# A change to a kernel

A Trainium2 kernel in raw Bass. Each change is traced through the code before it is run; then its result is given, and at the end why.

## The inputs

From the reference program:

~~~python
kernel_name = 'mk_cond_resid_d4_seqx_r4_97d714'
~~~

The reference program's inputs, by name, type and shape:

~~~text
x: float32 [2, 1024, 256]
cond_8: float32 [2, 8]
L0_cond_skill_gate: float32 [8, 256, 1024]
L0_cond_skill_up: float32 [8, 256, 1024]
L0_cond_skill_down: float32 [8, 1024, 256]
L0_cond_shared_gate: float32 [256, 1024]
L0_cond_shared_up: float32 [256, 1024]
L0_cond_shared_down: float32 [1024, 256]
L1_cond_W_base: float32 [256, 256]
L1_cond_b_base: float32 [256]
L1_cond_As: float32 [8, 16, 256]
L1_cond_Bs: float32 [8, 256, 16]
L2_cond_weight: float32 [8, 256, 256]
L2_cond_mask: float32 [256, 256]
L2_cond_bias: float32 [256]
L3_cond_weight: float32 [8, 256, 256]
L3_cond_mask: float32 [256, 256]
L3_cond_bias: float32 [256]
~~~

## The kernel

This version passes the check below. Lines that stand in the diff are not repeated here, as marked.

~~~python
from contextlib import ExitStack
import concourse.bass as bass
import concourse.mybir as mybir
# ... lines 4 to 9 stand in the diff
AX = mybir.AxisListType
BATCHES = 2
TOKENS = 1024
HID = 256
INNER = 1024
EXPERTS = 8
GROUPS = 8
# ... lines 17 to 22 stand in the diff
HALVES = TOKENS // TN
CPE = INNER // P
SHARED = EXPERTS
JOBS = 1 + TOP_K
# ... lines 27 to 32 stand in the diff
                                  mix2, mask2, mix3, mask3, biases, outT):
    with ExitStack() as ctx:
        def sb(name, shape, dt=F32):
            return ctx.enter_context(nc.sbuf_tensor(name, shape, dt))
        def bank(name):
# ... lines 38 to 43 stand in the diff
        gu_raw = sb("gu_raw", [P, 2, GU])
        gu_high = sb("gu_high", [P, 2, GU], F32R)
        gu_low = sb("gu_low", [P, 2, GU], F32R)
        dn_raw = sb("dn_raw", [P, 2, HID])
        dn_high = sb("dn_high", [P, 2, HID], F32R)
        dn_low = sb("dn_low", [P, 2, HID], F32R)
        gelu = sb("gelu", [P, HALVES, TN])
# ... lines 51 to 56 stand in the diff
        pick = sb("pick", [P, BATCHES, EXPERTS], U32)
        pick_safe = sb("pick_safe", [P, BATCHES, EXPERTS], U32)
        neg_max = sb("neg_max", [P, BATCHES])
        prob = sb("prob", [P, BATCHES, EXPERTS])
        prob_sum = sb("prob_sum", [P, BATCHES])
        top_w = sb("top_w", [P, BATCHES, TOP_K])
        top_scaled = sb("top_scaled", [P, BATCHES, TOP_K])
        pair_weight = sb("pair_weight", [P, BATCHES * PAIRS])
# ... lines 65 to 72 stand in the diff
        m3 = sb("m3", [P, KT, HID])
# ... lines 74 to 87 stand in the diff
        acc = [[bank(f"acc{k}_{t}") for t in range(HALVES)] for k in range(KT)]
# ... lines 89 to 105 stand in the diff
        gul_done = sem("gul_done")
        dnh_done = sem("dnh_done")
        dnl_done = sem("dnl_done")
        gate_done = sem("gate_done")
        up_done = sem("up_done")
        gelu_done = sem("gelu_done")
        h_done = sem("h_done")
        hh_done = sem("hh_done")
        hl_done = sem("hl_done")
        down_done = sem("down_done")
        pool_step = sem("pool_step")
        la_done = sem("la_done")
        base_done = sem("base_done")
# ... lines 119 to 132 stand in the diff
            def load(slot, expert, chunk, turn):
                if turn is not None:
                    sp.wait_ge(guh_done, 2 * turn - 1 + slot)
                    sp.wait_ge(gul_done, 2 * turn - 1 + slot)
                sp.dma_start(gu_raw[:, slot, :], w_gate_up[expert, chunk]).then_inc(gu_in[slot], 16)
                if turn is not None:
                    sp.wait_ge(dnh_done, 2 * turn - 1 + slot)
                    sp.wait_ge(dnl_done, 2 * turn - 1 + slot)
                sp.dma_start(dn_raw[:, slot, :], w_down[expert, chunk]).then_inc(dn_in[slot], 16)
            load(0, SHARED, 0, None)
            load(1, SHARED, 1, None)
            for t in range(HALVES):
# ... lines 145 to 154 stand in the diff
                for j in range(b == 0, JOBS):
                    if j == 0:
                        expert = SHARED
                    else:
                        expert = sp.value_load(pick_safe[0:1, b, j - 1:j], min_val=0, max_val=EXPERTS - 1)
                    first = b * PAIRS + j * PPE
# ... lines 161 to 166 stand in the diff
            def step(ins):
                nonlocal steps
# ... lines 169 to 174 stand in the diff
                                        base=k * P, pattern=[[-1, HID]], channel_multiplier=1))
            pool.wait_ge(cond_in, 16)
            pool.wait_ge(lora_w_in, 16 * BATCHES)
            pool.wait_ge(small_in, 16 * 6)
            step(pool.tensor_scalar(lora_w2[:], lora_w[:], LORA_SCALING, 0.0, ALU.mult, ALU.add))
            for b in range(BATCHES):
                pool.tensor_scalar(la_w[:, b, :], la[:], lora_w2[:, b:b + 1], 0.0, ALU.mult, ALU.add
                                   ).then_inc(la_done, 1)
            pool.tensor_tensor(base[:], base[:], eye[:], ALU.add).then_inc(base_done, 1)
            for mix, mask, out, arrived in ((g2, m2, a2, mix2_in), (g3, m3, r3, mix3_in)):
                pool.wait_ge(arrived, 16)
                for b in range(BATCHES):
                    dst = out[:, b].rearrange("p k n -> p (k n)")
                    step(pool.tensor_scalar(dst, mix[:, 0, :], logits[:, b, 0:1], 0.0, ALU.mult, ALU.add))
                    for g in range(1, GROUPS):
                        step(pool.tensor_scalar(term[:], mix[:, g, :], logits[:, b, g:g + 1], 0.0, ALU.mult, ALU.add))
# ... lines 191 to 214 stand in the diff
                         x[:, b, :, t * TN:(t + 1) * TN]).then_inc(xh_done, 1)
            def split_gate_up(slot, c, turn):
                act.wait_ge(gu_in[slot], 16 * turn + 16)
                if not isinstance(c, int) or c >= 2:
                    act.wait_ge(up_done, 2 * c - 2)
                act.copy(gu_high[:, slot, :], gu_raw[:, slot, :]).then_inc(guh_done, 1)
            def split_down(slot, c, turn):
                act.wait_ge(dn_in[slot], 16 * turn + 16)
                if not isinstance(c, int) or c >= 2:
                    act.wait_ge(down_done, 2 * c - 2)
                act.copy(dn_high[:, slot, :], dn_raw[:, slot, :]).then_inc(dnh_done, 1)
            def gelu_step(s, t, early=False):
                act.wait_ge(gate_done, s + 1)
                if not early:
                    act.wait_ge(h_done, s - 1)
                act.activation(gelu[:, t, :], gate[t][:], ACT.Gelu_apprx_tanh).then_inc(gelu_done, 1)
            def hidden_high(s, slot, t, early=False):
                act.wait_ge(h_done, s + 1)
                if not early:
                    act.wait_ge(down_done, s - 3)
                act.copy(h_high[:, slot, t, :], hidden[:, t, :]).then_inc(hh_done, 1)
            def chunk(c, slot, turn, last=False, early=False, before=None, after=None):
                if before:
                    before(0)
                gelu_step(2 * c, 0, early and c == 0)
                if not last:
                    split_gate_up(1 - slot, c + 1, turn + slot)
                hidden_high(2 * c, slot, 0, early)
                if after:
                    after(0)
                if before:
                    before(1)
                gelu_step(2 * c + 1, 1, early and c == 0)
                split_down(slot, c, turn)
                hidden_high(2 * c + 1, slot, 1, early)
                if after:
                    after(1)
            def x1_high(b, t):
                for k in range(KT):
                    act.wait_ge(x1_done, 1 + k + KT * (t + HALVES * b))
                    act.copy(x_high[:, b, k, t * TN:(t + 1) * TN],
                             x[:, b, k, t * TN:(t + 1) * TN]).then_inc(x1h_done, 1)
            def finish(b):
                for t in range(HALVES):
                    for k in range(KT):
                        n = k + KT * (t + HALVES * b)
                        act.wait_ge(final_mm, n + 1)
                        if b > 0:
# ... lines 263 to 283 stand in the diff
            for b in range(1, BATCHES):
                p0 = b * PAIRS
                chunk(2 * p0, 0, p0, after=lambda t: x1_high(b - 1, t))
                chunk(2 * p0 + 1, 1, p0)
                finish(b - 1)
                with act.Fori(p0 + 1, p0 + PAIRS - 1) as p:
                    chunk(2 * p, 0, p)
                    chunk(2 * p + 1, 1, p)
            chunk(BATCHES * CHUNKS - 2, 0, BATCHES * PAIRS - 1)
            chunk(BATCHES * CHUNKS - 1, 1, BATCHES * PAIRS - 1, last=True)
            for t in range(HALVES):
                x1_high(BATCHES - 1, t)
            finish(BATCHES - 1)
        @block.vector
        def _(dve):
            steps = 0
            def step(ins):
                nonlocal steps
                steps += 1
# ... lines 303 to 309 stand in the diff
            def split_gate_up(slot, c):
                dve.wait_ge(guh_done, c + 1)
                if not isinstance(c, int) or c >= 2:
                    dve.wait_ge(up_done, 2 * c - 2)
                dve.tensor_tensor(gu_low[:, slot, :], gu_raw[:, slot, :], gu_high[:, slot, :].bitcast(F32),
                                  ALU.subtract).then_inc(gul_done, 1)
            def split_down(slot, c):
                dve.wait_ge(dnh_done, c + 1)
                if not isinstance(c, int) or c >= 2:
                    dve.wait_ge(down_done, 2 * c - 2)
                dve.tensor_tensor(dn_low[:, slot, :], dn_raw[:, slot, :], dn_high[:, slot, :].bitcast(F32),
                                  ALU.subtract).then_inc(dnl_done, 1)
            def hidden_step(s, t, p, early=False):
                dve.wait_ge(gelu_done, s + 1)
                dve.wait_ge(up_done, s + 1)
                if not early:
                    dve.wait_ge(hl_done, s - 1)
                dve.scalar_tensor_tensor(hidden[:, t, :], gelu[:, t, :], pair_weight[:, bass.ds(p, 1)],
                                         up[t][:], ALU.mult, ALU.mult).then_inc(h_done, 1)
            def hidden_low(s, slot, t, early=False):
                dve.wait_ge(hh_done, s + 1)
                if not early:
                    dve.wait_ge(down_done, s - 3)
                dve.tensor_tensor(h_low[:, slot, t, :], hidden[:, t, :], h_high[:, slot, t, :].bitcast(F32),
                                  ALU.subtract).then_inc(hl_done, 1)
            def chunk(c, slot, p, last=False, early=False, before=None, after=None):
                if before:
                    before(0)
                hidden_step(2 * c, 0, p, early and c == 0)
                if not last:
                    split_gate_up(1 - slot, c + 1)
                hidden_low(2 * c, slot, 0, early)
                if after:
                    after(0)
                if before:
                    before(1)
                hidden_step(2 * c + 1, 1, p, early and c == 0)
                split_down(slot, c)
                hidden_low(2 * c + 1, slot, 1, early)
                if after:
# ... lines 350 to 356 stand in the diff
                for k in range(KT):
                    dve.wait_ge(x1h_done, 1 + k + KT * (t + HALVES * b))
# ... lines 359 to 367 stand in the diff
            dve.wait_ge(top_done, BATCHES)
            dve.tensor_scalar(neg_max[:], top[:, :, 0], -1.0, None, ALU.mult).then_inc(neg_done, 1)
            for b in range(BATCHES):
# ... lines 371 to 418 stand in the diff
            for b in range(1, BATCHES):
                p0 = b * PAIRS
                chunk(2 * p0, 0, p0, after=lambda t: x1(b - 1, t))
                chunk(2 * p0 + 1, 1, p0)
                with dve.Fori(p0 + 1, p0 + PAIRS - 1) as p:
                    chunk(2 * p, 0, p)
                    chunk(2 * p + 1, 1, p)
            chunk(BATCHES * CHUNKS - 2, 0, BATCHES * PAIRS - 1)
            chunk(BATCHES * CHUNKS - 1, 1, BATCHES * PAIRS - 1, last=True)
            for t in range(HALVES):
                x1(BATCHES - 1, t)
        @block.tensor
        def _(pe):
            def three_passes(out, parts, start, stop):
                n = len(parts)
                for i, (w_high, w_low, v_high, v_low) in enumerate(parts):
                    pe.matmul(out, w_high, v_high, start=start and i == 0, stop=False)
                    pe.matmul(out, w_high, v_low, start=False, stop=False)
                    ins = pe.matmul(out, w_low, v_high, start=False, stop=stop and i == n - 1)
                return ins
            def gate_up(c, t, slot, b, early=False):
                s = 2 * c + t
                if t == 0:
                    pe.wait_ge(guh_done, c + 1)
                    pe.wait_ge(gul_done, c + 1)
                if not early:
                    pe.wait_ge(h_done, s - 1)
                for j, (out, done) in enumerate(((gate[t], gate_done), (up[t], up_done))):
                    parts = []
                    for k in range(KT):
                        w = slice((j * KT + k) * P, (j * KT + k + 1) * P)
                        v = slice(t * TN, (t + 1) * TN)
                        parts.append((gu_high[:, slot, w], gu_low[:, slot, w], x_high[:, b, k, v], x_low[:, b, k, v]))
                    three_passes(out[:], parts, True, True).then_inc(done, 1)
            def down(c, t, slot, first=False, last=False):
                s = 2 * c + t
                pe.wait_ge(dnl_done, c + 1)
                pe.wait_ge(hh_done, s + 1)
                pe.wait_ge(hl_done, s + 1)
                for m in range(KT):
                    w = slice(m * P, (m + 1) * P)
                    ins = three_passes(acc[m][t][:], [(dn_high[:, slot, w], dn_low[:, slot, w],
# ... lines 461 to 467 stand in the diff
                    for m in range(KT):
                        w = slice(m * P, (m + 1) * P)
                        three_passes(acc[m][t][:], [(fold_high[:, b, k, w], fold_low[:, b, k, w],
                                                     x_high[:, b, k, v], x_low[:, b, k, v]) for k in range(KT)],
                                     True, True).then_inc(final_mm, 1)
            def pair(p, b):
                for slot in range(2):
                    for t in range(HALVES):
                        gate_up(2 * p + slot, t, slot, b)
# ... lines 477 to 510 stand in the diff
            with pe.Fori(1, FOLD_PAIR) as p:
                pair(p, 0)
            for n, (slot, t) in enumerate(((0, 0), (0, 1), (1, 0), (1, 1))):
                c = 2 * FOLD_PAIR + slot
                fold_products(n + 1, 2 * c + t, t)
                down(c - 1, t, 1 - slot)
                pe.wait_ge(fold_out, BATCHES * (n + 1))
                gate_up(c, t, slot, 0)
            with pe.Fori(FOLD_PAIR + 1, PAIRS) as p:
# ... lines 520 to 526 stand in the diff
                for t in range(HALVES):
                    gate_up(c + 1, t, 1, b)
                final(b - 1)
# ... lines 530 to 539 stand in the diff
           L0_cond_shared_up, L0_cond_shared_down, L1_cond_W_base, L1_cond_b_base, L1_cond_As, L1_cond_Bs,
           L2_cond_weight, L2_cond_mask, L2_cond_bias, L3_cond_weight, L3_cond_mask, L3_cond_bias):
    import numpy as np
    import concourse.bacc as bacc
    from concourse.bass_utils import run_bass_kernel_spmd
    def experts(skill, shared):
        return np.concatenate([np.asarray(skill), np.asarray(shared)[None]])
    def feature_rows(a):
        return np.swapaxes(a.reshape(*a.shape[:-2], KT, P, a.shape[-1]), -3, -2)
    def chunks(w):
        return feature_rows(w).reshape(EXPERTS + 1, P, KT, CPE, P).transpose(0, 3, 1, 2, 4)
    gates = chunks(experts(L0_cond_skill_gate, L0_cond_shared_gate))
    ups = chunks(experts(L0_cond_skill_up, L0_cond_shared_up))
    gate_up = np.stack([gates, ups], axis=3).reshape(EXPERTS + 1, CPE, P, GU)
    down = experts(L0_cond_skill_down, L0_cond_shared_down).reshape(EXPERTS + 1, CPE, P, HID)
    xT = feature_rows(np.asarray(x).transpose(0, 2, 1)).reshape(BATCHES, P, KT, HALVES, TN).transpose(0, 3, 1, 2, 4)
    def groups_rows(w):
        return feature_rows(np.asarray(w)).transpose(1, 0, 2, 3).reshape(P, GROUPS, KT * HID)
    arrays = {
        "xT": xT,
        "cond": np.asarray(cond_8),
        "w_gate_up": gate_up,
        "w_down": down,
        "w_base": feature_rows(np.asarray(L1_cond_W_base)),
        "lora_a": np.asarray(L1_cond_As).reshape(EXPERTS * RANK, HID),
        "lora_b": np.asarray(L1_cond_Bs).transpose(0, 2, 1).reshape(EXPERTS * RANK, HID),
        "mix2": groups_rows(L2_cond_weight),
# ... lines 567 to 574 stand in the diff
    for name, a in arrays.items():
        sent[name] = np.ascontiguousarray(a)
        args.append(nc.dram_tensor(name, a.shape, mybir.dt.from_np(a.dtype), kind="ExternalInput").ap())
    args.append(nc.dram_tensor("outT", _OUT, F32, kind="ExternalOutput").ap())
    bass_moe_lora_masked_mixtures(nc, *args)
    got = run_bass_kernel_spmd(nc, [sent], core_ids=[0]).results[0]["outT"]
    return got.reshape(BATCHES, HID, TOKENS).transpose(0, 2, 1)
~~~

## The check

Each version is built for the chip and then run in the instruction-level simulator with its race detector on. The run must end, and the outputs must be finite and agree with the reference within bounds. A version can fail by a data race, a semaphore race, a deadlock, NaN or inf, wrong values, a read of memory that it has not written, or a refusal by the build. The simulator fills memory that was never written with NaN and refuses most reads of bytes that still belong to an earlier tile.

## Change 1, to the kernel above

~~~diff
--- before.py
+++ after.py
@@ -4,6 +4,7 @@
 P = 128
 F32 = mybir.dt.float32
 F32R = mybir.dt.float32r
+BF16 = mybir.dt.bfloat16
 U32 = mybir.dt.uint32
 ALU = mybir.AluOpType
 ACT = mybir.ActivationFunctionType
@@ -17,6 +18,7 @@
 RANK = 16
 TOP_K = 2
 MOE_LAYERS = 12
+OPERANDS = 8
 LORA_SCALING = 32.0 / RANK
 KT = HID // P
 TN = 512
@@ -27,6 +29,7 @@
 CHUNKS = JOBS * CPE
 PAIRS = CHUNKS // 2
 PPE = CPE // 2
+WARM_UP = 12
 FOLD_PAIR = 8
 GU = 2 * KT * P
 def bass_moe_lora_masked_mixtures(nc, xT, cond, w_gate_up, w_down, w_base, lora_a, lora_b,
@@ -38,6 +41,10 @@
             return ctx.enter_context(nc.psum_tensor(name, [P, TN], F32))
         def sem(name):
             return ctx.enter_context(nc.semaphore(name))
+        def halves(name, shape):
+            return sb(name + "_high", shape, F32R), sb(name + "_low", shape, F32R)
+        def parts(name, shape):
+            return sb(name, shape), *halves(name, shape)
         x = sb("x", [P, BATCHES, KT, TOKENS])
         x_high = sb("x_high", [P, BATCHES, KT, TOKENS], F32R)
         x_low = sb("x_low", [P, BATCHES, KT, TOKENS], F32R)
@@ -51,6 +58,7 @@
         hidden = sb("hidden", [P, HALVES, TN])
         h_high = sb("h_high", [P, 2, HALVES, TN], F32R)
         h_low = sb("h_low", [P, 2, HALVES, TN], F32R)
+        zeros = sb("zeros", [P, P + TN], BF16)
         y = sb("y", [P, KT, TOKENS])
         logits = sb("logits", [P, BATCHES, EXPERTS])
         top = sb("top", [P, BATCHES, EXPERTS])
@@ -65,8 +73,8 @@
         lora_w = sb("lora_w", [P, BATCHES])
         lora_w2 = sb("lora_w2", [P, BATCHES])
         la = sb("la", [P, HID])
-        la_w = sb("la_w", [P, BATCHES, HID])
-        lb = sb("lb", [P, HID])
+        la_w, la_w_high, la_w_low = parts("la_w", [P, BATCHES, HID])
+        lb, lb_high, lb_low = parts("lb", [P, HID])
         eye = sb("eye", [P, KT, HID])
         base = sb("base", [P, KT, HID])
         m2 = sb("m2", [P, KT, HID])
@@ -74,14 +82,14 @@
         g2 = sb("g2", [P, GROUPS, KT * HID])
         g3 = sb("g3", [P, GROUPS, KT * HID])
         term = sb("term", [P, KT * HID])
-        bias = sb("bias", [P, 3, KT])
-        a1 = sb("a1", [P, BATCHES, KT, HID])
-        a2 = sb("a2", [P, BATCHES, KT, HID])
-        r3 = sb("r3", [P, BATCHES, KT, HID])
-        r23 = sb("r23", [P, BATCHES, KT, HID])
-        fold = sb("fold", [P, BATCHES, KT, HID])
-        fold_high = sb("fold_high", [P, BATCHES, KT, HID], F32R)
-        fold_low = sb("fold_low", [P, BATCHES, KT, HID], F32R)
+        bias, bias_high, bias_low = parts("bias", [P, KT, 4])
+        square = [P, BATCHES, KT, HID]
+        a2, a2_high, a2_low = parts("a2", square)
+        r3, r3_high, r3_low = parts("r3", square)
+        product = sb("product", square)
+        a1_high, a1_low = halves("a1", square)
+        r23_high, r23_low = halves("r23", square)
+        fold_high, fold_low = halves("fold", square)
         bias_out = sb("bias_out", [P, BATCHES, KT])
         gate = [bank(f"gate{i}") for i in range(HALVES)]
         up = [bank(f"up{i}") for i in range(HALVES)]
@@ -89,17 +97,22 @@
         cond_in = sem("cond_in")
         lora_w_in = sem("lora_w_in")
         x_in = [[sem(f"x_in{b}_{t}") for t in range(HALVES)] for b in range(BATCHES)]
+        x_first_in = [sem(f"x_first_in{k}") for k in range(KT)]
         gu_in = [sem(f"gu_in{i}") for i in range(2)]
         dn_in = [sem(f"dn_in{i}") for i in range(2)]
         mix2_in = sem("mix2_in")
         mix3_in = sem("mix3_in")
         small_in = sem("small_in")
+        zeros_done = sem("zeros_done")
+        weights_filled = sem("weights_filled")
         top_done = sem("top_done")
         pick_found = sem("pick_found")
         pick_done = sem("pick_done")
         neg_done = sem("neg_done")
         exp_done = sem("exp_done")
         route_step = sem("route_step")
+        xh_first = sem("xh_first")
+        xl_first = sem("xl_first")
         xh_done = sem("xh_done")
         xl_done = sem("xl_done")
         guh_done = sem("guh_done")
@@ -119,14 +132,15 @@
         mixes_done = sem("mixes_done")
         fold_mm = sem("fold_mm")
         fold_out = sem("fold_out")
-        foldh_done = sem("foldh_done")
-        foldl_done = sem("foldl_done")
+        operand_high = sem("operand_high")
+        operand_low = sem("operand_low")
         x1_done = sem("x1_done")
         x1h_done = sem("x1h_done")
         x1l_done = sem("x1l_done")
         final_mm = sem("final_mm")
         final_out = sem("final_out")
         stored = sem("stored")
+        last_stored = sem("last_stored")
         block = ctx.enter_context(nc.Block())
         @block.sync
         def _(sp):
@@ -145,10 +159,12 @@
                 sp.dma_start(x[:, 1, :, t * TN:(t + 1) * TN], xT[1, t]).then_inc(x_in[1][t], 16)
             for dst, src in ((la, lora_a), (lb, lora_b), (base, w_base), (m2, mask2), (m3, mask3), (bias, biases)):
                 sp.dma_start(dst[:], src).then_inc(small_in, 16)
-            with sp.Fori(1, PPE) as p:
+            load(0, SHARED, 2, 1)
+            load(1, SHARED, 3, 1)
+            sp.dma_start(g2[:, :, :], mix2).then_inc(mix2_in, 16)
+            with sp.Fori(2, PPE) as p:
                 load(0, SHARED, 2 * p, p)
                 load(1, SHARED, 2 * p + 1, p)
-            sp.dma_start(g2[:, :, :], mix2).then_inc(mix2_in, 16)
             sp.dma_start(g3[:, :, :], mix3).then_inc(mix3_in, 16)
             sp.wait_ge(pick_done, 1)
             for b in range(BATCHES):
@@ -161,6 +177,13 @@
                     with sp.Fori(0, PPE) as p:
                         load(0, expert, 2 * p, p + first)
                         load(1, expert, 2 * p + 1, p + first)
+            b = BATCHES - 1
+            for n in range(KT * HALVES):
+                t, k = n // KT, n % KT
+                sp.wait_ge(final_out, 1 + n + KT * HALVES * b)
+                sp.dma_start(outT[b, k, :, t * TN:(t + 1) * TN], y[:, k, t * TN:(t + 1) * TN]
+                             ).then_inc(last_stored, 16)
+            sp.wait_ge(last_stored, 16 * HALVES * KT)
         @block.gpsimd
         def _(pool):
             steps = 0
@@ -169,6 +192,10 @@
                 steps += 1
                 ins.then_inc(pool_step, 1)
                 pool.wait_ge(pool_step, steps)
+            for b in range(BATCHES):
+                pool.dma_start(lora_w[:, b:b + 1],
+                               cond[b].unsqueeze(1).to_broadcast([EXPERTS, RANK])
+                               ).then_inc(lora_w_in, 16)
             step(pool.memset(eye[:], 0.0))
             for k in range(KT):
                 step(pool.affine_select(out=eye[:, k, :], in_=eye[:, k, :], compare_op=ALU.not_equal, fill=1.0,
@@ -191,24 +218,23 @@
                         step(pool.tensor_tensor(dst, dst, term[:], ALU.add))
                     step(pool.tensor_tensor(out[:, b], out[:, b], mask[:], ALU.mult))
                     pool.tensor_tensor(out[:, b], out[:, b], eye[:], ALU.add).then_inc(mixes_done, 1)
-            for b in range(BATCHES):
+            for b in range(BATCHES - 1):
                 for t in range(HALVES):
                     for k in range(KT):
                         pool.wait_ge(final_out, 1 + k + KT * (t + HALVES * b))
                         pool.dma_start(outT[b, k, :, t * TN:(t + 1) * TN],
                                        y[:, k, t * TN:(t + 1) * TN]).then_inc(stored, 16)
-            pool.wait_ge(stored, 16 * BATCHES * HALVES * KT)
+            pool.wait_ge(stored, 16 * (BATCHES - 1) * HALVES * KT)
         @block.scalar
         def _(act):
             act.dma_start(logits[:].rearrange("p b e -> p (b e)"),
                           cond.rearrange("b e -> (b e)").unsqueeze(0).to_broadcast([P, BATCHES * EXPERTS])
                           ).then_inc(cond_in, 16)
-            for t in range(HALVES):
-                act.dma_start(x[:, 0, :, t * TN:(t + 1) * TN], xT[0, t]).then_inc(x_in[0][t], 16)
-            for b in range(BATCHES):
-                act.dma_start(lora_w[:, b:b + 1],
-                              cond[b].unsqueeze(1).to_broadcast([EXPERTS, RANK])
-                              ).then_inc(lora_w_in, 16)
+            for k in range(KT):
+                act.dma_start(x[:, 0, k, 0:TN], xT[0, 0, :, k, :]).then_inc(x_first_in[k], 16)
+            act.dma_start(x[:, 0, :, TN:], xT[0, 1]).then_inc(x_in[0][1], 16)
+            def operand(high, whole):
+                act.copy(high[:], whole[:]).then_inc(operand_high, 1)
             def split_x_high(b, t):
                 act.wait_ge(x_in[b][t], 16)
                 act.copy(x_high[:, b, :, t * TN:(t + 1) * TN],
@@ -263,21 +289,36 @@
                             act.wait_ge(stored, 16 * KT * HALVES * b)
                         act.activation(y[:, k, t * TN:(t + 1) * TN], acc[k][t][:], ACT.Identity,
                                        bias=bias_out[:, b, k:k + 1]).then_inc(final_out, 1)
-            split_x_high(0, 0)
-            split_gate_up(0, 0, 0)
-            split_x_high(0, 1)
             act.wait_ge(neg_done, 1)
             for b in range(BATCHES):
                 act.activation(prob[:, b, :], top[:, b, :], ACT.Exp, bias=neg_max[:, b:b + 1]).then_inc(exp_done, 1)
+            for k in range(KT):
+                act.wait_ge(x_first_in[k], 16)
+                act.copy(x_high[:, 0, k, 0:TN], x[:, 0, k, 0:TN]).then_inc(xh_first, 1)
+            split_x_high(0, 1)
             chunk(0, 0, 0, early=True)
-            chunk(1, 1, 0, early=True)
-            for t in range(HALVES):
-                split_x_high(1, t)
-            with act.Fori(1, FOLD_PAIR + 1) as p:
+            chunk(1, 1, 0, early=True, after=lambda t: split_x_high(1, t))
+            with act.Fori(1, FOLD_PAIR - 1) as p:
                 chunk(2 * p, 0, p)
                 chunk(2 * p + 1, 1, p)
-            act.wait_ge(fold_out, 3 * BATCHES)
-            act.copy(fold_high[:], fold[:]).then_inc(foldh_done, 1)
+            c = 2 * (FOLD_PAIR - 1)
+            def loaded_operands(t):
+                if t == 0:
+                    act.wait_ge(la_done, BATCHES)
+                    act.wait_ge(small_in, 16 * 6)
+                    operand(la_w_high, la_w)
+                    operand(lb_high, lb)
+                    operand(bias_high, bias)
+                else:
+                    act.wait_ge(mixes_done, 2 * BATCHES)
+                    operand(a2_high, a2)
+            chunk(c, 0, FOLD_PAIR - 1, before=loaded_operands)
+            chunk(c + 1, 1, FOLD_PAIR - 1, before=lambda t: t == 0 and operand(r3_high, r3))
+            def split_product(n):
+                act.wait_ge(fold_out, BATCHES * n)
+                operand((a1_high, r23_high, fold_high)[n - 1], product)
+            chunk(c + 2, 0, FOLD_PAIR, before=lambda t: split_product(t + 1))
+            chunk(c + 3, 1, FOLD_PAIR, before=lambda t: t == 0 and split_product(3))
             with act.Fori(FOLD_PAIR + 1, PAIRS) as p:
                 chunk(2 * p, 0, p)
                 chunk(2 * p + 1, 1, p)
@@ -303,7 +344,7 @@
                 ins.then_inc(route_step, 1)
                 dve.wait_ge(route_step, steps)
             def split_x_low(b, t):
-                dve.wait_ge(xh_done, 1 + t + HALVES * b)
+                dve.wait_ge(xh_done, t + HALVES * b)
                 dve.tensor_tensor(x_low[:, b, :, t * TN:(t + 1) * TN], x[:, b, :, t * TN:(t + 1) * TN],
                                   x_high[:, b, :, t * TN:(t + 1) * TN].bitcast(F32), ALU.subtract
                                   ).then_inc(xl_done, 1)
@@ -350,7 +391,10 @@
                     after(1)
             def x1(b, t):
                 c = (b + 1) * CHUNKS
-                dve.wait_ge(down_done, 2 * c - 1 + t)
+                if b == BATCHES - 1:
+                    dve.wait_ge(down_done, 2 * c - 2 * (1 - t))
+                else:
+                    dve.wait_ge(down_done, 2 * c - 1 + t)
                 for k in range(KT):
                     dve.tensor_tensor(x[:, b, k, t * TN:(t + 1) * TN], acc[k][t][:],
                                       x[:, b, k, t * TN:(t + 1) * TN], ALU.add).then_inc(x1_done, 1)
@@ -359,9 +403,8 @@
                     dve.tensor_tensor(x_low[:, b, k, t * TN:(t + 1) * TN], x[:, b, k, t * TN:(t + 1) * TN],
                                       x_high[:, b, k, t * TN:(t + 1) * TN].bitcast(F32), ALU.subtract
                                       ).then_inc(x1l_done, 1)
-            split_x_low(0, 0)
-            split_gate_up(0, 0)
-            split_x_low(0, 1)
+            dve.memset(zeros[:], 0.0).then_inc(zeros_done, 1)
+            dve.memset(pair_weight[:], 1.0).then_inc(weights_filled, 1)
             dve.wait_ge(cond_in, 16)
             for b in range(BATCHES):
                 dve.max(top[:, b, :], logits[:, b, :]).then_inc(top_done, 1)
@@ -371,48 +414,78 @@
                 dve.max_index(pick[:, b, :], top[:, b, :], logits[:, b, :]).then_inc(pick_found, 1)
             dve.wait_ge(pick_found, BATCHES)
             dve.tensor_scalar(pick_safe[:], pick[:], float(EXPERTS - 1), None, ALU.min).then_inc(pick_done, 1)
-            dve.wait_ge(exp_done, BATCHES)
-            step(dve.reduce_sum(prob_sum[:], prob[:], AX.X))
-            step(dve.reciprocal(prob_sum[:], prob_sum[:]))
-            for b in range(BATCHES):
-                step(dve.tensor_scalar(top_w[:, b, :], prob[:, b, 0:TOP_K], prob_sum[:, b:b + 1], None, ALU.mult))
-            step(dve.reduce_sum(prob_sum[:], top_w[:], AX.X))
-            step(dve.reciprocal(prob_sum[:], prob_sum[:]))
-            for b in range(BATCHES):
-                step(dve.tensor_scalar(top_w[:, b, :], top_w[:, b, :], prob_sum[:, b:b + 1], None, ALU.mult))
-            scale = 1.0 / MOE_LAYERS
-            step(dve.tensor_scalar(top_scaled[:], top_w[:], scale, None, ALU.mult))
-            step(dve.scalar_tensor_tensor(top_w[:], top_w[:], 1.0 - scale, top_scaled[:], ALU.mult, ALU.add))
-            step(dve.memset(pair_weight[:], 1.0))
-            for b in range(BATCHES):
-                for j in range(TOP_K):
-                    a = b * PAIRS + (1 + j) * PPE
-                    step(dve.tensor_scalar(pair_weight[:, a:a + PPE], pair_weight[:, a:a + PPE],
-                                           top_w[:, b, j:j + 1], None, ALU.mult))
-            chunk(0, 0, 0, early=True)
-            chunk(1, 1, 0, early=True)
-            for t in range(HALVES):
-                split_x_low(1, t)
-            with dve.Fori(1, FOLD_PAIR) as p:
+            dve.wait_ge(gu_in[0], 16)
+            dve.tensor_copy(gu_high[:, 0, :], gu_raw[:, 0, :]).then_inc(guh_done, 1)
+            split_gate_up(0, 0)
+            for k in range(KT):
+                dve.wait_ge(xh_first, k + 1)
+                dve.tensor_tensor(x_low[:, 0, k, 0:TN], x[:, 0, k, 0:TN], x_high[:, 0, k, 0:TN].bitcast(F32),
+                                  ALU.subtract).then_inc(xl_first, 1)
+            split_x_low(0, 1)
+            def router_weights(t):
+                if t == 1:
+                    dve.wait_ge(exp_done, BATCHES)
+                    step(dve.reduce_sum(prob_sum[:], prob[:], AX.X))
+                    step(dve.reciprocal(prob_sum[:], prob_sum[:]))
+                    for b in range(BATCHES):
+                        step(dve.tensor_scalar(top_w[:, b, :], prob[:, b, 0:TOP_K], prob_sum[:, b:b + 1], None,
+                                               ALU.mult))
+                    step(dve.reduce_sum(prob_sum[:], top_w[:], AX.X))
+                    step(dve.reciprocal(prob_sum[:], prob_sum[:]))
+                    for b in range(BATCHES):
+                        step(dve.tensor_scalar(top_w[:, b, :], top_w[:, b, :], prob_sum[:, b:b + 1], None, ALU.mult))
+            def pair_weights():
+                scale = 1.0 / MOE_LAYERS
+                step(dve.tensor_scalar(top_scaled[:], top_w[:], scale, None, ALU.mult))
+                step(dve.scalar_tensor_tensor(top_w[:], top_w[:], 1.0 - scale, top_scaled[:], ALU.mult, ALU.add))
+                for b in range(BATCHES):
+                    for j in range(TOP_K):
+                        a = b * PAIRS + (1 + j) * PPE
+                        step(dve.tensor_scalar(pair_weight[:, a:a + PPE], pair_weight[:, a:a + PPE],
+                                               top_w[:, b, j:j + 1], None, ALU.mult))
+            dve.wait_ge(weights_filled, 1)
+            chunk(0, 0, 0, early=True, after=router_weights)
+            chunk(1, 1, 0, early=True, after=lambda t: split_x_low(1, t))
+            pair_weights()
+            with dve.Fori(1, FOLD_PAIR - 1) as p:
                 chunk(2 * p, 0, p)
                 chunk(2 * p + 1, 1, p)
+            operands = 0
+            def operand(low, whole, high):
+                nonlocal operands
+                operands += 1
+                dve.wait_ge(operand_high, operands)
+                dve.tensor_tensor(low[:], whole[:], high[:].bitcast(F32), ALU.subtract).then_inc(operand_low, 1)
+            def loaded_operands(t):
+                if t == 0:
+                    operand(la_w_low, la_w, la_w_high)
+                    operand(lb_low, lb, lb_high)
+                    operand(bias_low, bias, bias_high)
+                else:
+                    operand(a2_low, a2, a2_high)
+            c = 2 * (FOLD_PAIR - 1)
+            chunk(c, 0, FOLD_PAIR - 1, before=loaded_operands)
+            chunk(c + 1, 1, FOLD_PAIR - 1, before=lambda t: t == 0 and operand(r3_low, r3, r3_high))
             def fold_stage(n, t):
                 dve.wait_ge(fold_mm, n)
                 if n == 1:
                     dve.wait_ge(base_done, 1)
+                elif n < 4:
+                    dve.wait_ge(operand_low, 4 + n)
                 for b, pbank in enumerate((gate[t], up[t])):
                     whole = pbank[:].rearrange("p (k n) -> p k n", k=KT)
                     if n == 1:
-                        ins = dve.tensor_tensor(a1[:, b], whole, base[:], ALU.add)
+                        ins = dve.tensor_tensor(product[:, b], whole, base[:], ALU.add)
                     elif n == 4:
-                        ins = dve.tensor_tensor(bias_out[:, b, :], pbank[:, 0:KT], bias[:, 2, :], ALU.add)
+                        ins = dve.tensor_tensor(bias_out[:, b, :], pbank[:, 0:2 * KT:2], bias[:, :, 2], ALU.add)
                     else:
-                        ins = dve.tensor_copy((r23 if n == 2 else fold)[:, b], whole)
+                        ins = dve.tensor_copy(product[:, b], whole)
                     ins.then_inc(fold_out, 1)
+                if n < 4:
+                    low, high = ((a1_low, a1_high), (r23_low, r23_high), (fold_low, fold_high))[n - 1]
+                    operand(low, product, high)
             chunk(2 * FOLD_PAIR, 0, FOLD_PAIR, before=lambda t: fold_stage(1 + t, t))
             chunk(2 * FOLD_PAIR + 1, 1, FOLD_PAIR, before=lambda t: fold_stage(3 + t, t))
-            dve.wait_ge(foldh_done, 1)
-            dve.tensor_tensor(fold_low[:], fold[:], fold_high[:].bitcast(F32), ALU.subtract).then_inc(foldl_done, 1)
             with dve.Fori(FOLD_PAIR + 1, PAIRS) as p:
                 chunk(2 * p, 0, p)
                 chunk(2 * p + 1, 1, p)
@@ -461,7 +534,7 @@
                                                        h_high[:, slot, t, :], h_low[:, slot, t, :])], first, last)
                 ins.then_inc(down_done, 1)
             def final(b):
-                pe.wait_ge(foldl_done, 1)
+                pe.wait_ge(operand_low, OPERANDS)
                 for t in range(HALVES):
                     pe.wait_ge(x1l_done, KT * (t + 1 + HALVES * b))
                     v = slice(t * TN, (t + 1) * TN)
@@ -477,34 +550,34 @@
                         down(2 * p + slot - 1, t, 1 - slot)
             def fold_products(n, s, t):
                 pe.wait_ge(h_done, s - 1)
-                if n == 1:
-                    pe.wait_ge(la_done, BATCHES)
-                    pe.wait_ge(small_in, 16 * 6)
-                elif n == 2:
-                    pe.wait_ge(mixes_done, 2 * BATCHES)
-                else:
-                    pe.wait_ge(fold_out, 2 * BATCHES)
+                pe.wait_ge(operand_low, (3, 5, 7, 7)[n - 1])
                 for b, out in enumerate((gate[t], up[t])):
                     for m in range(KT):
                         w = slice(m * P, (m + 1) * P)
                         block_out = out[:, m * HID:(m + 1) * HID]
                         if n == 1:
-                            ins = pe.matmul(block_out, lb[:, w], la_w[:, b, :], start=True, stop=True)
-                            continue
-                        if n == 2:
-                            parts = [(a2[:, b, k, w], r3[:, b, k, :]) for k in range(KT)]
+                            parts = [(lb_high[:, w], lb_low[:, w], la_w_high[:, b, :], la_w_low[:, b, :])]
+                        elif n == 2:
+                            parts = [(a2_high[:, b, k, w], a2_low[:, b, k, w], r3_high[:, b, k, :], r3_low[:, b, k, :])
+                                     for k in range(KT)]
                         elif n == 3:
-                            parts = [(a1[:, b, k, w], r23[:, b, k, :]) for k in range(KT)]
+                            parts = [(a1_high[:, b, k, w], a1_low[:, b, k, w], r23_high[:, b, k, :],
+                                      r23_low[:, b, k, :]) for k in range(KT)]
                         else:
-                            block_out = out[:, m:m + 1]
-                            parts = [(r23[:, b, k, w], bias[:, 0, k:k + 1]) for k in range(KT)]
-                            parts += [(r3[:, b, k, w], bias[:, 1, k:k + 1]) for k in range(KT)]
-                        for i, (lhsT, rhs) in enumerate(parts):
-                            ins = pe.matmul(block_out, lhsT, rhs, start=i == 0, stop=i == len(parts) - 1)
+                            block_out = out[:, 2 * m:2 * m + 2]
+                            parts = [(r23_high[:, b, k, w], r23_low[:, b, k, w], bias_high[:, k, 0:2],
+                                      bias_low[:, k, 0:2]) for k in range(KT)]
+                            parts += [(r3_high[:, b, k, w], r3_low[:, b, k, w], bias_high[:, k, 1:3],
+                                       bias_low[:, k, 1:3]) for k in range(KT)]
+                        ins = three_passes(block_out, parts, True, True)
                 ins.then_inc(fold_mm, 1)
-            for t in range(HALVES):
-                pe.wait_ge(xl_done, 1 + t)
-                gate_up(0, t, 0, 0, early=True)
+            pe.wait_ge(zeros_done, 1)
+            for _ in range(WARM_UP):
+                pe.matmul(gate[0][:], zeros[:, 0:P], zeros[:, P:], start=True, stop=True)
+            pe.wait_ge(xl_first, KT)
+            gate_up(0, 0, 0, 0, early=True)
+            pe.wait_ge(xl_done, 1)
+            gate_up(0, 1, 0, 0, early=True)
             for t in range(HALVES):
                 gate_up(1, t, 1, 0)
                 down(0, t, 0, first=True)
@@ -520,7 +593,7 @@
                 pair(p, 0)
             for b in range(1, BATCHES):
                 c = b * CHUNKS
-                pe.wait_ge(xl_done, HALVES * (b + 1))
+                pe.wait_ge(xl_done, HALVES * (b + 1) - 1)
                 for t in range(HALVES):
                     gate_up(c, t, 0, b)
                     down(c - 1, t, 1, last=True)
@@ -530,10 +603,18 @@
                 for t in range(HALVES):
                     pe.wait_ge(final_out, KT * (t + 1 + HALVES * (b - 1)))
                     down(c, t, 0, first=True)
-                with pe.Fori(b * PAIRS + 1, (b + 1) * PAIRS) as p:
+                with pe.Fori(b * PAIRS + 1, (b + 1) * PAIRS - (b == BATCHES - 1)) as p:
                     pair(p, b)
+            b, c = BATCHES - 1, BATCHES * CHUNKS - 2
             for t in range(HALVES):
-                down(BATCHES * CHUNKS - 1, t, 1, last=True)
+                gate_up(c, t, 0, b)
+                down(c - 1, t, 1)
+            gate_up(c + 1, 0, 1, b)
+            down(c, 0, 0)
+            gate_up(c + 1, 1, 1, b)
+            down(c + 1, 0, 1, last=True)
+            down(c, 1, 0)
+            down(c + 1, 1, 1, last=True)
             final(BATCHES - 1)
 _OUT = (BATCHES, KT, P, TOKENS)
 def kernel(x, cond_8, L0_cond_skill_gate, L0_cond_skill_up, L0_cond_skill_down, L0_cond_shared_gate,
@@ -567,8 +648,8 @@
         "mask2": feature_rows(np.asarray(L2_cond_mask)),
         "mix3": groups_rows(np.asarray(L3_cond_weight).transpose(0, 2, 1)),
         "mask3": feature_rows(np.asarray(L3_cond_mask).T),
-        "biases": np.stack([np.asarray(v).reshape(KT, P) for v in (L1_cond_b_base, L2_cond_bias, L3_cond_bias)]
-                           ).transpose(2, 0, 1),
+        "biases": np.stack([np.asarray(v).reshape(KT, P) for v in (L1_cond_b_base, L2_cond_bias, L3_cond_bias,
+                                                                   L3_cond_bias)]).transpose(2, 1, 0),
     }
     nc = bacc.Bacc("TRN2", target_bir_lowering=False, num_devices=1)
     sent, args = {}, []
~~~

### Trace

1. Hunks in order.
- Constants `BF16`, `OPERANDS = 8`, `WARM_UP = 12`; helpers `halves`, `parts`.
- SBUF: `zeros`; high/low pairs for la_w, lb, bias, a2, r3, a1, r23, fold; `product` replaces a1/r23/fold.
- Semaphores: x_first_in, zeros_done, weights_filled, xh_first, xl_first, operand_high/low, last_stored.
- SP: turn 1 peeled, mix2 earlier, last batch's stores. Pool: lora_w loads, stores only batch 0.
- ACT: first x half per k, pairs 7 and 8 unrolled with operand splits.
- DVE: first gate/up high split, later router, fold lows, new `x1` threshold.
- PE: warm-up, three-pass fold, reordered tail. Host: bias packing.

2. Space, in bytes per partition. x family 49152; gu 12288; dn 6144; gelu and hidden 8192; h halves 16384; zeros 1280; y 8192: 101632. Router tensors, pair_weight, lora_w pair: 480, giving 102112. la 1024, la_w 6144, lb 3072, eye/base/m2/m3 8192: 120544. g2+g3 32768, term 2048, bias 96: 155456. a2 and r3 24576, product 4096, a1/r23/fold halves 24576, bias_out 16: 208720. The Trainium skill's SBUF page leaves about 208 KiB, 212992. It fits with about 4,100 to spare; padding a dozen small tensors does not use that.

3. Two engines now increment `guh_done`. Can DVE's `wait_ge(guh_done, 1)` be met by ACT? ACT's first increment is in `split_gate_up(1, 1, 0)`, after `act.wait_ge(gate_done, 1)`. PE gives that only after `gul_done >= 1`, which DVE increments after its own wait. So DVE's copy is always increment 1. SP's refill of gu_raw slot 0 waits for guh 1 and gul 1, so DVE's wait for `gu_in[0] >= 16` precedes the next increment. ACT next uses slot 0 at c=2, with `gu_in[0] >= 32` and `up_done >= 2`.

4. x counts. `xT` is (B, HALVES, P, KT, TN), so `xT[0, 0, :, k, :]` is [128, 512]. ACT increments xh_first per k; DVE waits k+1; PE waits `xl_first >= 2`. xh_done is now 1 for (0,1), 2 for (1,0), 3 for (1,1), exactly `t + HALVES * b`. xl_done runs to 3, and PE waits 1, then `HALVES * 2 - 1` = 3.

5. Startup cycle? ACT waits `neg_done`, which DVE gives from cond alone before it needs any ACT product. DVE then waits xh_first, which ACT gives without further DVE work. No circle.

6. SP: `load(0, SHARED, 2, 1)` waits guh/gul 1 and dnh/dnl 1; slot 1 waits 2. Chunks 0 and 1 need only the turn-0 loads, x half loads (before the peeled loads) and slot 0's turn-1 gate/up. `Fori(2, PPE)` runs 2 and 3. mix3 follows turn 3, well before ACT's mixes wait in pair 7. Pool issues the lora_w loads, then waits for the full 32.

7. Router. `pair_weight` is filled under `weights_filled`, waited for before hidden_step reads column 0. `pair_weights()` runs after chunk 1 and writes 4..11 and 16..23; pair 4 is the first reader. top_w is computed in chunk 0's `after(1)`, behind exp_done and stepped waits.

8. Warm-up: zeros is bf16, stationary 128 columns, moving 512, output one bank gate[0]. zeros_done covers the memset; nobody reads gate[0] until gate_done 1, and gate_up restarts with start=True. PE matmuls complete in program order.

9. Operand counts. In pair 7, ACT produces la_w 1, lb 2, bias 3, a2 4, r3 5, after la_done 2, small_in 96 and mixes_done 4. DVE follows in that order, operand_low 1..5. In pair 8, a1 is 6, r23 is 7, fold is 8 = OPERANDS. PE waits (3, 5, 7, 7): n=1 needs la_w, lb; n=2 a2, r3; n=3 a1 and r23; n=4 r23, r3, bias. All are covered.

10. Is `product` overwritten while read? Stage 1 writes it, fold_out 2, ACT copies (high 6), DVE subtracts (low 6). Stage 2 waits `operand_low >= 4 + 2` = 6, and DVE had already waited high 6. Stage 3 waits 7 likewise. Both readers precede each overwrite, and DVE's read follows its write through ACT's fold_out wait.

11. Deadlock in pair 8? PE n=1: s=32, h_done 31, low 3; down(15,0); fold_out 2; gate_up(16,0). DVE stage 1 needs fold_mm 1 and ACT high 6, whose ACT code stands before gelu(32). Next, PE's second fold needs low 5, and waits fold_out 4. DVE reaches stage 2 after hidden_step(32), with gate_up(16,0) issued, and hidden_low(32), needing down_done 29. Third: low 7 comes inside stage 2; fold_out 6 comes in chunk 17 after hidden_step(33), gate_up(16,1) issued. Fourth: low 7 again, fold_out 8. It advances. Banks gate[t]/up[t] are rewritten only after the matching fold_out.

12. Fold legality. Each block's start comes after the previous block in the bank has finished; the PSUM page says start clears bits, not data. So block 0 survives. n=4 writes columns 0:2 and 2:4, and DVE reads 0 and 2. Host order is (base, L2, L3, L3) over (P, KT, 4): `0:2` puts base first, `1:3` puts L2 first, and column 2 adds L3. The values agree. The two-column operands start at element multiples; the Trainium skill states no further rule for float32r.

13. PE tail. `Fori(13, 23)` ends with pair 22 and down_done 90. down(45,*) gives 92, down(46,0) 93, down(47,0) 94, down(46,1) 95, down(47,1) 96. `x1` for the last batch waits 94 and 96, the last writers of acc[.][0] and acc[.][1]. Does the swap harm waits counted in the old order? hidden_high for s=94 and 95 needs 91 and 92, split_down(47) needs 92: all from before the swap.

14. Tail progress: gate_up(47,1) needs h_done 94, available after gate_up(46,1). down(47,0) needs dnl 48, after hidden_step(95), which needs gate_up(47,1), already issued. x_high half 0 of batch 1 is overwritten only after down 94, behind gate_up(47,*). No cycle, no early write.

15. Stores. Pool stores batch 0 to stored 64, which ACT waits for before reusing y. SP waits final_out 5..8 and last_stored 64. bias_out reaches ACT through PE's fold_out 8 wait and final_mm.

16. Nothing found fails. The riskiest new access is the reuse of `product`, closed by `dve.wait_ge(operand_low, 4 + n)` with the operand_high wait before it; the remaining doubt is the tight space and the two-column float32r matmuls. The forecast is a pass.

Verdict before the run: it passes the check (chance of passing: 86 in 100).

### Result

The version passed the check.

## Why change 1 passed

A near version failed with a semaphore race:

~~~text
SemaphoreRace: Activation (I-629) waits for semaphore $106 x_first_in >= 16, which can be met by Activation (I-622) (incremented it to 16) and also by Activation (I-623) (incremented it to 32): on hardware the wait may pass after either.
~~~

From that version to this one:

~~~diff
--- before.py
+++ after.py
@@ -98,5 +98,5 @@
         lora_w_in = sem("lora_w_in")
         x_in = [[sem(f"x_in{b}_{t}") for t in range(HALVES)] for b in range(BATCHES)]
-        x_first_in = sem("x_first_in")
+        x_first_in = [sem(f"x_first_in{k}") for k in range(KT)]
         gu_in = [sem(f"gu_in{i}") for i in range(2)]
         dn_in = [sem(f"dn_in{i}") for i in range(2)]
@@ -141,4 +141,5 @@
         final_out = sem("final_out")
         stored = sem("stored")
+        last_stored = sem("last_stored")
         block = ctx.enter_context(nc.Block())
         @block.sync
@@ -181,6 +182,7 @@
                 t, k = n // KT, n % KT
                 sp.wait_ge(final_out, 1 + n + KT * HALVES * b)
-                sp.dma_start(outT[b, k, :, t * TN:(t + 1) * TN], y[:, k, t * TN:(t + 1) * TN]).then_inc(stored, 16)
-            sp.wait_ge(stored, 16 * BATCHES * HALVES * KT)
+                sp.dma_start(outT[b, k, :, t * TN:(t + 1) * TN], y[:, k, t * TN:(t + 1) * TN]
+                             ).then_inc(last_stored, 16)
+            sp.wait_ge(last_stored, 16 * HALVES * KT)
         @block.gpsimd
         def _(pool):
@@ -223,5 +225,5 @@
                         pool.dma_start(outT[b, k, :, t * TN:(t + 1) * TN],
                                        y[:, k, t * TN:(t + 1) * TN]).then_inc(stored, 16)
-            pool.wait_ge(stored, 16 * BATCHES * HALVES * KT)
+            pool.wait_ge(stored, 16 * (BATCHES - 1) * HALVES * KT)
         @block.scalar
         def _(act):
@@ -230,5 +232,5 @@
                           ).then_inc(cond_in, 16)
             for k in range(KT):
-                act.dma_start(x[:, 0, k, 0:TN], xT[0, 0, :, k, :]).then_inc(x_first_in, 16)
+                act.dma_start(x[:, 0, k, 0:TN], xT[0, 0, :, k, :]).then_inc(x_first_in[k], 16)
             act.dma_start(x[:, 0, :, TN:], xT[0, 1]).then_inc(x_in[0][1], 16)
             def operand(high, whole):
@@ -292,11 +294,9 @@
                 act.activation(prob[:, b, :], top[:, b, :], ACT.Exp, bias=neg_max[:, b:b + 1]).then_inc(exp_done, 1)
             for k in range(KT):
-                act.wait_ge(x_first_in, 16 * (k + 1))
+                act.wait_ge(x_first_in[k], 16)
                 act.copy(x_high[:, 0, k, 0:TN], x[:, 0, k, 0:TN]).then_inc(xh_first, 1)
             split_x_high(0, 1)
             chunk(0, 0, 0, early=True)
-            chunk(1, 1, 0, early=True)
-            for t in range(HALVES):
-                split_x_high(1, t)
+            chunk(1, 1, 0, early=True, after=lambda t: split_x_high(1, t))
             with act.Fori(1, FOLD_PAIR - 1) as p:
                 chunk(2 * p, 0, p)
~~~

The easiest place to break was the first half of x, now loaded by two DMAs. ACT issues both back to back, then copies slice k as soon as its own load is in.

The near version gave both loads one semaphore and waited for `16 * (k + 1)`. Its message says `x_first_in >= 16` can be met by I-622 (to 16) or I-623 (to 32), so the wait does not identify the load. Issue order does not help. The Trainium skill's DMA page says completion is not FIFO per issuing engine. It also says that two DMAs in flight on one semaphore can mix their per-engine increments, so that data is read stale; the remedy is one semaphore per in-flight slot.

This version has `x_first_in = [sem(f"x_first_in{k}") for k in range(KT)]`, `.then_inc(x_first_in[k], 16)` and `act.wait_ge(x_first_in[k], 16)`. Each semaphore gets exactly one increment of 16, so only that load can meet the wait. PE then waits `xl_first` for both slices. The rule comes from the message and the skill page together. The move of `split_x_high(1, t)` into the `after` of ACT's `chunk(1, 1, 0)` and the separate `last_stored` for SP's stores also differ, but the message concerns neither.

The trace in hindsight. The forecast was right. Steps 3 to 15 support it, chiefly the reuse of `product` in step 10 and the reordered tail in steps 13 and 14. One gap: step 4 starts from "ACT increments xh_first per k" and never tests the wait on `x_first_in[k]` against two loads in flight, which is where the near version failed. Step 2's 208720 bytes and about 4,100 spare recount correctly, but its remark on padding is a guess. The pass settles for this check the doubts of step 16, the space and the two-column float32r matmuls; a chip run of them is not run.

To carry over. When one load is split into several DMAs in flight and each part is consumed on its own, check that every partial wait is on a semaphore that no other DMA increments, unless that increment is ordered after the wait or after the increments that the wait counts.
